# A change to a kernel

A Trainium2 kernel in raw Bass. Each change is traced through the code before it is run; then its result is given, and at the end why.

## The inputs

From the reference program:

~~~python
kernel_name = 'mk_gnn_preln_d1_gnn_r8_b2c915'
_drawn_inputs = setup_inputs
def setup_inputs(seed: int=0):
    np.random.seed(seed)
    _w = jnp.asarray
    def _rec_inputs():
        import jax
        import jax.numpy as jnp
        _gk = jax.random.key(seed)
        x = -0.000202 + 1 * jax.random.normal(jax.random.fold_in(_gk, 1), (6250, 128), jnp.float32)
        src = jax.random.randint(jax.random.fold_in(_gk, 2), (100000,), 0, 6250, jnp.int32)
        dst = jax.random.randint(jax.random.fold_in(_gk, 3), (100000,), 0, 6250, jnp.int32)
        _o = jnp.argsort(dst, stable=True)
        src = src[_o]
        dst = dst[_o]
        edge_attr_128 = 9.41057e-06 + 1 * jax.random.normal(jax.random.fold_in(_gk, 11), (100000, 128), jnp.float32)
        return (x, src, dst, edge_attr_128)
    x, src, dst, edge_attr_128 = _rec_inputs()
    def _L0_gnn_setup():
        import jax, jax.numpy as jnp
        import numpy as np
        ALPHA = 0.2
        N_NODES = 6250
        N_EDGES = 200000
        IN_F = 128
        OUT_F = 128
        key = jax.random.key(seed)
        k1, k2, k3, k4, k5 = jax.random.split(key, 5)
        x = jax.random.normal(k1, (N_NODES, IN_F), dtype=jnp.float32)
        edge = jax.random.randint(k2, (2, N_EDGES), 0, N_NODES, dtype=jnp.int64)
        edge_embed = jax.random.normal(k3, (N_EDGES, OUT_F), dtype=jnp.float32)
        a = jax.random.normal(k4, (OUT_F, IN_F + OUT_F), dtype=jnp.float32) * (1.414 * np.sqrt(2.0 / (OUT_F + IN_F + OUT_F)))
        a_2 = jax.random.normal(k5, (1, OUT_F), dtype=jnp.float32) * (1.414 * np.sqrt(2.0 / (1 + OUT_F)))
        return {'x': x, 'edge': edge, 'edge_embed': edge_embed, 'a': a, 'a_2': a_2}
    _L0_gnn_all = _L0_gnn_setup()
    _L0_gnn_in = {k: v for k, v in _L0_gnn_all.items() if k in ('a', 'a_2')}
    del _L0_gnn_all
    return {'x': x, 'src': src, 'dst': dst, 'edge_attr_128': edge_attr_128, 'L0_gnn_a': _L0_gnn_in['a'], 'L0_gnn_a_2': _L0_gnn_in['a_2']}
def setup_inputs(seed=0):
    import zlib
    import numpy as np
    out = dict(_drawn_inputs(seed))
    spreads = {}
    factors = {}
    for name, (base, spread) in spreads.items():
        noise = np.random.default_rng([zlib.crc32(name.encode()), seed]).standard_normal(out[name].shape)
        drawn = base * np.exp(spread * noise) if base else spread * noise
        out[name] = jnp.asarray(drawn.astype(out[name].dtype))
    for name, factor in factors.items():
        out[name] = (out[name] * factor).astype(out[name].dtype)
    return out
~~~

## The kernel

This version passes the check below. Parts that the changes do not touch are left out, as marked.

~~~python
from contextlib import ExitStack
import numpy as np
import concourse.bass as bass
from concourse import mybir
ALU = mybir.AluOpType
ACT = mybir.ActivationFunctionType
F32 = mybir.dt.float32
BF16 = mybir.dt.bfloat16
I16 = mybir.dt.int16
I32 = mybir.dt.int32
U32 = mybir.dt.uint32
AX_X = mybir.AxisListType.X
ENGINE = mybir.EngineType
P = 128
NODES, EDGES, FEAT = 6250, 100000, 128
# ... lines 16 to 18 left out
WINDOWS = -(-NODES // P)
BUCKETS = WINDOWS + 1
# ... lines 21 to 23 left out
GT = 8
RG = 7
RT = GT * RG
ROUNDS = -(-(COLS + 1) // RT)
TILES = ROUNDS * RT
GROUPS = ROUNDS * RG
LAST_FULL = COLS - (GROUPS - 1) * GT
CHUNKS = [2, 4, 4, 3, 1]
assert sum(CHUNKS) == ROUNDS and RT >= BUCKETS - 1
FIRST = [sum(CHUNKS[:c]) for c in range(len(CHUNKS))]
STEP_ROUND = [FIRST[c] + c for c in range(len(CHUNKS))]
STEP_ROUNDS = ROUNDS + len(CHUNKS)
STEPS = STEP_ROUNDS * RG
MAXT = max(CHUNKS) * RT
SLOTS = 2 * RG
ROW = FEAT + 4
PROB, PLACE = FEAT, FEAT + 1
SPAN = 9
BB = 5
DVE_HALF, DVE_BUFS, ACT_BUFS = 25, 3, 2
# ... lines 44 to 46 left out
BACKS = RG
# ... lines 48 to 51 left out
NO_CHECK = "the table's entries are clamped on chip"
FETCH = 5
AHEAD = 3
# ... lines 55 to 65 stand in the diff
def blocks_scores(entry):
    return entry[0] in ("scan", "rank") or (entry[0] == "table" and entry[1] > 0)
def fed_by(entry):
    what, *at = entry
    if what == "feed":
        return at[0], at[1]
# ... lines 72 to 77 stand in the diff
        if blocks_scores(entry):
            sorted_since = True
        groups = fed_by(entry)
        if groups:
            if sorted_since and last is not None:
                late.add(groups[0])
            sorted_since, last = False, groups
    return late
LATE = late_lookups()
def stretches(c, r0, r1, g0):
    cuts = {r0, r1} | {r for r in (r1 - 1, CHUNKS[c]) if r0 < r < r1}
    if (c == 0 and r0 == 0) or g0 in LATE:
# ... lines 90 to 92 left out
def run_feeds(engine, g0, n, feed_group):
    lo, hi = g0 + (g0 in LATE), g0 + n - 1
    if lo > g0 and n > 1:
        feed_group(g0)
    if hi - lo > 1:
        with engine.Fori(lo, hi) as g:
            feed_group(g)
    elif hi > lo:
        feed_group(lo)
    feed_group(hi)
def run_pairs(engine, c, r0, r1, g0, per, step, feed_group):
    after = {(j + 1) * RG // per - 1: j for j in range(per)}
    for lo, hi in stretches(c, r0, r1, g0):
# ... lines 106 to 119 left out
def gnn_kernel(nc, x, src, edge_attr, a, a_2, out):
    ctx = ExitStack()
    with ctx:
# ... lines 123 to 129 left out
        feed = sb("feed", [P, SLOTS * GT * ROW], F32)
        back = sb("back", [P, BACKS * GT * ROW], F32)
        acc = sb("acc", [P, (BUCKETS + SPAN - 1) * ROW], F32)
        table = sb("table", [65, STEPS * GT], I32)
# ... lines 134 to 141 left out
        bucket = sb("bucket", [P, TILES], BF16)
        dest = sb("dest", [P, SLOTS * GT], U32)
        junk = sb("junk", [P, GT, P], BF16)
# ... lines 145 to 147 left out
        node_w = sb("node_w", [P, FEAT], F32)
        A2T = sb("A2T", [P, FEAT], F32)
        A1w = sb("A1w", [P, FEAT], F32)
        ident = sb("ident", [P, P], F32)
# ... lines 152 to 174 left out
        score = inv
# ... lines 176 to 179 left out
        hot, count = sorting[:, 0:BUCKETS * MAXT], sorting[:, BUCKETS * MAXT:]
        picked = sb("picked", [P, BB * MAXT], F32)
# ... lines 182 to 191 left out
        stats = feed[:, (SLOTS * GT - 3) * ROW:(SLOTS * GT - 3) * ROW + 6 * WINDOWS]
        psum = ctx.enter_context(nc.psum_tensor("psum", [P, 8 * 512], F32))
        psum_sets = psum[:, 0:6 * 512].rearrange("p (s b f) -> p s b f", s=2, b=3)
        SCORES = 6
        SUMS, SHIFTS, BEFORE, FIRST_TILE = 0, 400, 450, 504
        CONSTS, EDGE_W, NUMBERS, LANES, ZERO = 7, 0, FEAT, 192, 192 + P
        assert FEAT + BUCKETS <= LANES
        assert SUMS + MAXT + RT <= SHIFTS and BEFORE + BUCKETS < FIRST_TILE < 512
        def ranks(c, lo, n, rows=P):
            return bank(5 if c == 0 else SCORES, lo, n, rows)
        def bank(b, lo, n, rows=P):
            return psum[0:rows, b * 512 + lo:b * 512 + lo + n]
        names = """a_loaded src_loaded pool_set released landed fed vec hots_done ends_done shift_done picks_done picks_added counted_done shifts_done shifts_added
            bases_done first_done started_done pairs_done table_done place_made placeT_done placeT_copied place_stored
# ... lines 206 to 219 stand in the diff
        place_sem = [sem(f"place{k}") for k in range(RG)]
        filled = [sem(f"filled{c}") for c in range(len(CHUNKS))]
        scattered = [sem(f"scattered{k}") for k in range(RG)]
        back_sem = [sem(f"back{k}") for k in range(RG)]
        feed_g = feed[:, :].rearrange("p (g r) -> p g r", r=GT * ROW)
        back_g = back[:, :].rearrange("p (g r) -> p g r", r=GT * ROW)
# ... lines 226 to 232 stand in the diff
        def own_rows(w, n):
            return self_early[:, w:w + n, :] if w < SELF_EARLY else self_late[:, w - SELF_EARLY:w - SELF_EARLY + n, :]
# ... lines 235 to 240 left out
        LAST_WIN, LAST_OUT = (BUCKETS - 1) * ROW, 5 * 512 + (PER_BANK - 1) * (FEAT + 1)
        def load_values(engine, S, what, n, most):
            _, vals = nc.values_load_multi_w_load_instructions(
                table[what:what + 1, bass.ds(S * GT, n)], engines=[engine],
# ... lines 245 to 248 left out
        LAST = len(CHUNKS) - 1
        FINAL_LOADS = (WINDOWS - 1) // X_PART + 1 + 2
        LAST_STEP = STEP_ROUND[LAST] * RG
# ... lines 252 to 258 stand in the diff
            return feed_g[:, bass.ds(slot, 1), :].rearrange("p g (u r) -> p (g u) r", r=ROW)
        FILL_AHEAD = 7
        for c in range(1, len(CHUNKS)):
            for r in range(FIRST[c], FIRST[c] + CHUNKS[c]):
                assert r >= ROUNDS - 2 or r + FILL_AHEAD >= STEP_ROUND[c] + CHUNKS[c] + 1
        block = ctx.enter_context(nc.Block())
        @block.sync
        def _(sp):
# ... lines 267 to 269 left out
            def load_places(g, k):
                rows = places[bass.ds(g * GT, GT), :].rearrange("(a t) p -> a (t p)", a=1)
                sp.dma_start(place_rows[:, bass.ds(g % PLACE_BUFS, 1), :].rearrange("p a n -> p (a n)"),
                             rows.to_broadcast([P, GT * P])).then_inc(place_sem[k], 16)
# ... lines 274 to 277 left out
            for n, (dst, part) in enumerate(x_windows(acc_w)):
                if dst.shape[0] < P:
                    sp.wait_ge(pool_set, 3)
                sp.dma_start(dst, part).then_inc(x_sem[n], 16)
            def fill(r, c):
                sp.dma_start(ordered_g[bass.ds(r * RG, RG), :, :].rearrange("g p r -> p g r"),
                             empty[:, :, :].to_broadcast([P, RG, GT * ROW])).then_inc(filled[c], 16)
# ... lines 285 to 343 left out
            for k in range(RG):
# ... lines 345 to 349 left out
                else:
                    last = feed_g[:, slot, :].rearrange("p (u r) -> p u r", r=ROW)
# ... lines 352 to 354 left out
                    sp.dma_start(last[0:TAIL, LAST_FULL, 0:FEAT], edge_attr[COLS * P:EDGES, :]).then_inc(load_sem[k], 16)
                    sp.wait_ge(load_sem[k], 16 * (r + 3))
            sp.wait_ge(table_done, len(CHUNKS))
            sp.wait_ge(self_saved, 16)
            for dst, part in x_windows(fin_x):
                sp.dma_start(dst, part).then_inc(final_loaded, 16)
# ... lines 361 to 364 left out
            def start_chunk(c):
                for k in range(RG):
                    sp.wait_ge(scattered[k], 16 * scatters(k, FIRST[c] + CHUNKS[c]))
                for q in range(FETCH):
                    S = STEP_ROUND[c] * RG + q
                    sp.wait_ge(step_done, S - RG + 1)
# ... lines 371 to 382 left out
        def _(pool):
            pool.memset(src_row[:, COLS:TILES], WINDOWS * P).then_inc(pool_set, 1)
            pool.memset(acc_w[:, :, FEAT:ROW], 0.0).then_inc(pool_set, 1)
            pool.memset(acc_w[:, WINDOWS - 1, 0:FEAT], 0.0).then_inc(pool_set, 1)
# ... lines 387 to 393 left out
            pool.memset(ident[:, :], 0.0).then_inc(pool_set, 1)
# ... lines 395 to 406 left out
            for m in (ident, ident_bf):
                pool.affine_select(out=m[:, :], in_=m[:, :], compare_op=ALU.not_equal, fill=1.0, base=0,
                                   pattern=[[-1, P]], channel_multiplier=1).then_inc(pool_set, 1)
            pool.iota(pair_no[:, :], [[1, MAXT + RT]], base=0, channel_multiplier=0,
                      allow_small_or_imprecise_dtypes=True).then_inc(pool_set, 1)
            pool.iota(psum_set[:, 0:(MAXT + RT) // (2 * GT) * 2 * GT], [[0, (MAXT + RT) // (2 * GT)], [3 * 512, 2], [0, GT]],
                      base=0, channel_multiplier=0, allow_small_or_imprecise_dtypes=True).then_inc(pool_set, 1)
            pool.iota(psum_set[:, (MAXT + RT) // (2 * GT) * 2 * GT:], [[3 * 512, (GT + (MAXT + RT) % (2 * GT)) // GT], [0, GT]],
                      base=0, channel_multiplier=0, allow_small_or_imprecise_dtypes=True).then_inc(pool_set, 1)
            tags = feed[:, :].rearrange("p (n r) -> p n r", r=ROW)
# ... lines 417 to 438 stand in the diff
                        ).then_inc(scattered[k], 16)
            for c in range(len(CHUNKS)):
                pool.wait_ge(filled[c], 16 * (CHUNKS[c] + 1))
                lo, hi = FIRST[c], FIRST[c] + CHUNKS[c]
                if c == 0 or hi - lo < 3:
                    for r in range(lo, hi):
                        scatter_round(r, r % 2)
                else:
                    if lo % 2:
                        scatter_round(lo, 1)
                    with pool.Fori((lo + 1) // 2, hi // 2) as i:
# ... lines 450 to 454 left out
            for n in range(1, FIN_UNITS, 2):
                at = slice(NW * n, NW * n + NW)
                pool.wait_ge(self_scaled, n // 2 * NW + NW)
                pool.tensor_tensor(fin_x[:, at, :], fin_x[:, at, :], own_rows(at.start, NW), ALU.add).then_inc(pool_added, 1)
        @block.scalar
        def _(act):
# ... lines 461 to 467 left out
            act.copy(A1w[:, :], bank(SCORES, 128, P)).then_inc(weights_copied, 1)
            act.copy(A2T[:, :], bank(SCORES, 256, P)).then_inc(weights_copied, 1)
            act.copy(a2_wide, bank(SCORES, 384, P)).then_inc(weights_copied, 1)
            act.wait_ge(weights_step, 2)
            act.copy(node_w[:, :], bank(SCORES, 0, P)).then_inc(weights_copied, 1)
# ... lines 473 to 476 left out
            def node_relu():
                act.wait_ge(var_done, 1)
                act.activation(rstd[:, :], moments[:, :, 1], ACT.Sqrt, bias=eps_col[:, :]).then_inc(std_done, 1)
# ... lines 480 to 488 stand in the diff
                def save(n):
                    at = windows_of(n)
                    act.wait_ge(self_done, n + 1)
                    act.copy(acc_w[:, at, 0:FEAT], bank(2 + n % 2, 0, (at.stop - at.start) * P).rearrange("p (k f) -> p k f", f=P))\
                       .then_inc(self_copied, 1)
                act.wait_ge(dots_done, WINDOWS)
# ... lines 495 to 505 left out
                act.dma_start(self_part, acc[:, 0:WINDOWS * ROW]).then_inc(self_saved, 16)
            def scale_rows(g):
# ... lines 508 to 511 left out
                act.activation(tags[:, :, PLACE], place16[:, bass.ds(g * GT, GT)], ACT.Copy).then_inc(tagged, 1)
                act.activation(dest[:, bass.ds((g % SLOTS) * GT, GT)], src_row[:, bass.ds(g * GT, GT)], ACT.Copy)
                act.wait_ge(prob_done, g + 1)
# ... lines 515 to 520 stand in the diff
                    scale_rows(g - 1)
                if isinstance(g, int) and (g == GROUPS - 1 or g + 1 in LATE):
                    scale_rows(g)
            def shift_chunk(c):
                tiles = CHUNKS[c] * RT
# ... lines 526 to 532 stand in the diff
                                   scale=shift[:, b:b + 1]).then_inc(shifts_done, 1)
            def read_back(S, k):
                act.dma_start(back_g[:, k:k + 1, :],
                              ordered_g[bass.ds(S, 1), :, :].rearrange("g p r -> p g r")).then_inc(back_sem[k], 16)
            def start_chunk(c):
                if 0 < c < LAST - 1:
                    act.wait_ge(step_done, STEP_ROUND[c] * RG - RG + FETCH)
                for q in range(RG):
                    act.wait_ge(scattered[q], 16 * scatters(q, FIRST[c] + CHUNKS[c]))
# ... lines 542 to 544 left out
            def step(c, r, k):
                S = step_no(c, r, k)
                if not isinstance(S, int) or S >= 2:
                    act.wait_ge(step_done, S - 1)
# ... lines 549 to 555 left out
                if not isinstance(S, int) or S > 0:
                    act.wait_ge(act_hot, S)
                tags = back_g[:, k, :].rearrange("p (u r) -> p u r", r=ROW)
                n, mine = dve_hots(c), GT - dve_hots(c)
                for u in range(n, GT):
                    v = u - n
                    act.activation(apart[:, v * P:(v + 1) * P], lanes[:, :], ACT.Abs, bias=tags[:, u, PLACE:PLACE + 1],
                                   scale=-1.0).then_inc(apart_done, 1)
                act.wait_ge(apart_done, aparts(c, S) + mine)
                u0 = hot_buffer(k) * GT
                act.activation(hots[:, u0 + n:u0 + GT, :].rearrange("p u n -> p (u n)"), apart[:, 0:mine * P], ACT.Relu,
                               bias=1.0, scale=-1.0).then_inc(act_hot, 1)
                if c == LAST and LAST_STEP + ADD_LAG <= S:
                    act.wait_ge(acc_done, S - ADD_LAG + 1)
                    act.copy(psum_sets[:, S % 2, 1:, 0:PER_BANK * (FEAT + 1)],
                             empty[:, 0, 0:2 * PER_BANK * (FEAT + 1)].rearrange("p (b f) -> p b f", b=2)).then_inc(rest_cleared, 1)
            for what, *at in PLAN:
                if what == "stats":
# ... lines 574 to 583 stand in the diff
                    run_pairs(act, *at, step, feed_group)
            for n in range(FIN_UNITS):
                cnt = min(WINDOWS, NW * n + NW) - NW * n
                act.wait_ge(scaledT_done, n + 1)
                act.copy(last_T[:, n % 2, 0:cnt, :].rearrange("p k f -> p (k f)"), bank(n % 2, 0, cnt * P)).then_inc(scaledT_copied, 1)
# ... lines 589 to 591 left out
                if n + 1 < FIN_UNITS and n % 2 == 0:
                    for w in range(NW * n + NW, NW * n + 2 * NW):
                        act.activation(own_rows(w, 1)[:, 0, :], own_rows(w, 1)[:, 0, :], ACT.Copy,
                                       scale=kept[:, w:w + 1]).then_inc(self_scaled, 1)
        @block.tensor
        def _(pe):
# ... lines 598 to 605 left out
            pe.transpose(bank(SCORES, 128, P), a_sb[:, 0:FEAT], ident[:, :])
            pe.transpose(bank(SCORES, 256, P), a_sb[:, FEAT:2 * FEAT], ident[:, :])
            pe.matmul(bank(SCORES, 384, P), a2_row, ones_row, start=True, stop=True).then_inc(weights_step, 1)
            pe.wait_ge(weights_copied, 3)
# ... lines 610 to 612 left out
            def rank_sums(c):
                pe.wait_ge(ends_done, c + 1)
                pe.matmul(ranks(c, SHIFTS, BUCKETS), below[:, :], ends[:, 1:BUCKETS + 1], start=True, stop=False)
                pe.matmul(ranks(c, SHIFTS, BUCKETS), above[:, :], ends[:, 0:BUCKETS], start=False, stop=True)
                pe.matmul(ranks(c, BEFORE, BUCKETS + 1), ones_bf[:, :], ends[:, :], start=True, stop=True)\
                  .then_inc(shift_done, 1)
            def first_tiles(c):
# ... lines 620 to 632 stand in the diff
                    k, a = b % DVE_BUFS, DVE_BUFS + b % ACT_BUFS
# ... lines 634 to 645 stand in the diff
                              start=b == DVE_HALF, stop=False, skip_group_check=True)
            def table_sums(c):
                npairs = CHUNKS[c] * RT + RT
                pe.wait_ge(ranked, c + 1)
                pe.wait_ge(started_done, c + 1)
                pe.matmul(ranks(c, SUMS, npairs, 65), ones_bf[0:BUCKETS, 0:65], started[:, 0:npairs],
                          start=True, stop=True).then_inc(pairs_done, 1)
            def self_products():
                def product(n):
# ... lines 655 to 657 left out
                    for k in range(min(WINDOWS, NW * n + NW) - NW * n):
                        last = pe.matmul(bank(2 + n % 2, k * P, P), last_T[:, n % 2, k, :], A1w[:, :], start=True, stop=True)
                    last.then_inc(self_done, 1)
                pe.wait_ge(relu_done, WINDOWS)
                for n in range(FIN_UNITS):
                    if n >= 2:
                        pe.wait_ge(selfT_copied, n - 1)
                    for k, w in enumerate(range(NW * n, min(WINDOWS, NW * n + NW))):
                        last = pe.transpose(bank(n % 2, k * P, P), acc_w[:, w, 0:FEAT], ident[:, :])
                    last.then_inc(selfT_done, 1)
# ... lines 668 to 670 left out
            def look_up(g):
                pe.wait_ge(place_hot_done, g + 1)
                for u in range(GT):
                    for part in range(3):
                        last = pe.matmul(bank(SCORES, u * BUCKETS, BUCKETS), place_hot[:, u * P:(u + 1) * P],
                                         score_parts[:, part, :], start=part == 0, stop=part == 2)
                last.then_inc(node_scores, 1)
            def feed_group(g):
                if not isinstance(g, int) or (g < GROUPS - 1 and g + 1 not in LATE):
                    look_up(g + 1)
            ahead = {}
            def step(c, r, k):
                S = step_no(c, r, k)
                outs = ahead.pop(k) if k > 0 else load_values(ENGINE.PE, S, PRODUCT, GT, LAST_OUT)
                if not isinstance(S, int) or S >= 2:
                    pe.wait_ge(acc_done, S - 1)
                if isinstance(S, int) and S == 0:
                    pe.wait_ge(rest_zero, 1)
                if c == LAST - 1:
                    pe.wait_ge(first_cleared, S - STEP_ROUND[c] * RG + 1)
# ... lines 691 to 693 left out
                for u in range(GT):
                    if u == 0:
                        pe.wait_ge(dve_hot, S + 1)
                        if c == LAST and S >= LAST_STEP + ADD_LAG:
                            pe.wait_ge(rest_cleared, S - ADD_LAG - LAST_STEP + 1)
                    if u == dve_hots(c):
                        pe.wait_ge(act_hot, S + 1)
# ... lines 701 to 703 left out
                    n = (k * GT + u) * ROW
                    last = pe.matmul(psum[:, bass.ds(outs[u], FEAT + 1)], hots[:, hot_buffer(k) * GT + u, :],
                                     back[:, n:n + FEAT + 1], start=False, stop=u == GT - 1,
                                     skip_group_check=True)
                last.then_inc(step_done, 1)
            read_out = None
            for what, *at in PLAN:
                groups = fed_by((what, *at))
# ... lines 712 to 714 left out
                    look_up(groups[0])
                if what == "scan":
# ... lines 717 to 728 stand in the diff
                    read_out = table_done, at[0] + 1
                elif what == "nodes":
                    pe.wait_ge(parts_done, 1)
                    look_up(0)
# ... lines 733 to 739 stand in the diff
                    run_pairs(pe, *at, step, feed_group)
            pe.wait_ge(acc_done, STEPS)
            def last_products(n):
                pe.wait_ge(scaledT_copied, n + 1)
                if n >= 2:
                    pe.wait_ge(result_done, NW * (n - 1))
                for k in range(min(WINDOWS, NW * n + NW) - NW * n):
                    last = pe.matmul(bank(2 + n % 2, k * P, P), last_T[:, n % 2, k, :], A2T[:, :], start=True, stop=True)
                last.then_inc(out_ready, 1)
            for n in range(FIN_UNITS):
                if n >= 2:
                    pe.wait_ge(scaledT_copied, n - 1)
                for k, w in enumerate(range(NW * n, min(WINDOWS, NW * n + NW))):
                    last = pe.transpose(bank(n % 2, k * P, P), acc_w[:, w, 0:FEAT], ident[:, :])
                last.then_inc(scaledT_done, 1)
# ... lines 755 to 758 left out
        def _(dve):
# ... lines 760 to 766 left out
            tmp = picked[:, 0:TILES].bitcast(I32)
            done(dve.tensor_scalar(tmp, src_row[:, :], 7, None, ALU.arith_shift_right))
            done(dve.tensor_copy(bucket[:, :], tmp))
            done(dve.tensor_scalar(tmp, src_row[:, :], P - 1, None, ALU.bitwise_and))
            dve.tensor_copy(place_bf, tmp).then_inc(place_made, 1)
            dve.tensor_copy(place16[:, :], tmp).then_inc(vec, 1)
# ... lines 773 to 797 stand in the diff
                before = ranks(c, BEFORE, BUCKETS + 1)
                done(dve.tensor_copy(rows_before[:, :], before))
                done(dve.scalar_tensor_tensor(out=window_tiles_i[:, :], in0=before[:, 1:], scalar=float(P - 1),
# ... lines 801 to 806 left out
                done(dve.scalar_tensor_tensor(out=tiles_to[:, :], in0=tiles_before[:, :], scalar=float(P),
                                              in1=rows_before[:, 0:BUCKETS], op0=ALU.mult, op1=ALU.subtract))
                dve.scalar_tensor_tensor(out=shift[:, :], in0=ranks(c, SHIFTS, BUCKETS), scalar=-1.0, in1=tiles_to[:, :],
                                         op0=ALU.add, op1=ALU.add).then_inc(bases_done, 1)
# ... lines 811 to 827 stand in the diff
                dve.tensor_scalar(pa, ri, low + mid, low + mid, ALU.arith_shift_right, ALU.logical_shift_left)\
                   .then_inc(vec, 1)
# ... lines 830 to 835 left out
                done(dve.tensor_scalar(src_row[:, t0:t0 + tiles], pa, float(STEP_ROUND[c] * RT * P), None, ALU.add))
                dve.sem_inc(ranked, 1)
            def table_chunk(c):
                tiles = CHUNKS[c] * RT
                dve.wait_ge(pool_set, 21)
                npairs = tiles + RT
# ... lines 842 to 852 left out
                dve.tensor_scalar(adds[:, :, 0], steps[ADD:ADD + 1, :, 0], row, None, ALU.mult).then_inc(vec, 1)
                dve.tensor_scalar(adds[:, :, 1], passed[ADD:ADD + 1, :, GT - 1], row, None, ALU.mult).then_inc(vec, 1)
# ... lines 855 to 866 left out
            def node_stats():
                dve.wait_ge(pool_set, 24)
                for w in range(WINDOWS):
                    if w % X_PART == 0:
                        dve.wait_ge(x_sem[w // X_PART], 16)
                    dve.bn_stats(stats[:, w * 6:(w + 1) * 6], acc[:, w * ROW:w * ROW + FEAT]).then_inc(stats_done, 1)
                dve.wait_ge(stats_done, WINDOWS)
                both = stats.rearrange("p (w s) -> p w s", s=6)
# ... lines 875 to 880 left out
                done(dve.tensor_scalar(mean, mean, -0.5, None, ALU.mult))
                done(dve.tensor_scalar(half_gap, half_gap, 0.5, None, ALU.mult))
                done(dve.tensor_tensor(half_gap, half_gap, half_gap, ALU.mult))
                dve.scalar_tensor_tensor(out=var, in0=var, scalar=1.0 / FEAT, in1=half_gap, op0=ALU.mult,
                                         op1=ALU.add).then_inc(var_done, 1)
# ... lines 886 to 891 stand in the diff
                done(dve.tensor_copy(score_parts[:, 0, 0:WINDOWS], full))
                done(dve.tensor_tensor(rest, full, score_parts[:, 0, 0:WINDOWS], ALU.subtract))
# ... lines 894 to 900 stand in the diff
                                  lane[:, :], None, ALU.is_equal).then_inc(place_hot_done, 1)
                shape = [P, GT, BUCKETS]
                dve.tensor_tensor(window_hot[:, :, :],
                                  bank(CONSTS, NUMBERS, BUCKETS).rearrange("p (a w) -> p a w", a=1).to_broadcast(shape),
                                  bucket[:, bass.ds(g * GT, GT)].rearrange("p (t a) -> p t a", a=1).to_broadcast(shape),
                                  ALU.is_equal).then_inc(window_hot_done, 1)
                for u in range(GT):
                    dve.scalar_tensor_tensor(out=junk[:, u, :],
# ... lines 909 to 914 stand in the diff
                dve.tensor_tensor(chosen[:, :, 0:BUCKETS],
                                  bank(SCORES, 0, GT * BUCKETS).rearrange("p (t w) -> p t w", w=BUCKETS),
                                  window_hot[:, :, :], ALU.mult).then_inc(chosen_done, 1)
                dve.wait_ge(chosen_done, g + 1)
                dve.wait_ge(edge_dots, (g + 1) * GT)
                if not isinstance(g, int) or g > 0:
# ... lines 921 to 923 left out
                if not isinstance(g, int) or g > 1:
                    dve.wait_ge(prob_done, g - 1)
# ... lines 926 to 935 stand in the diff
                new = psum_sets[:, bass.ds(S % 2, 1), :, 0:PER_BANK * (FEAT + 1)]\
                    .rearrange("p s b (w f) -> p (s b) w f", w=PER_BANK)
                def wait():
                    dve.wait_ge(step_done, S + 1)
                    if not isinstance(S, int) or S > 0:
                        dve.wait_ge(acc_done, S)
                if others is None:
                    wait()
                    dve.tensor_tensor(sums, sums, new, ALU.add).then_inc(acc_done, 1)
                    return
                with dve.If(others >= PER_BANK * ROW):
# ... lines 947 to 949 left out
                    dve.tensor_copy(new[:, 1:], bank(CONSTS, ZERO, 1).rearrange("p (b f) -> p b f", b=1)
                                    .to_broadcast([P, 2, PER_BANK * (FEAT + 1)]).rearrange("p b (w f) -> p b w f", w=PER_BANK))
                wait()
                dve.tensor_tensor(sums[:, 0], sums[:, 0], new[:, 0], ALU.add).then_inc(acc_done, 1)
# ... lines 954 to 958 left out
            def step(c, r, k):
                S = step_no(c, r, k)
                lag = not isinstance(S, int) or S >= ADD_LAG
                if isinstance(S, int) and S == 0:
                    dve.wait_ge(self_saved, 16)
                    dve.memset(psum_sets[:, :, 1:, 0:PER_BANK * (FEAT + 1)], 0.0).then_inc(rest_zero, 1)
                    dve.memset(acc[:, :], 0.0).then_inc(acc_zero, 1)
# ... lines 966 to 968 left out
                if c == LAST - 1:
                    dve.wait_ge(acc_done, S - ADD_LAG + 1)
                    dve.tensor_copy(psum_sets[:, bass.ds(S % 2, 1), 0, 0:PER_BANK * (FEAT + 1)],
                                    bank(CONSTS, ZERO, 1).rearrange("p (b f) -> p b f", b=1).to_broadcast([P, 1, PER_BANK * (FEAT + 1)]))\
                       .then_inc(first_cleared, 1)
# ... lines 974 to 976 left out
                tags = back_g[:, k, :].rearrange("p (u r) -> p u r", r=ROW)
                dve.tensor_tensor(hots[:, u0:u0 + n, :],
                                  bank(CONSTS, LANES, P).rearrange("p (a n) -> p a n", a=1).to_broadcast(shape),
                                  tags[:, 0:n, PLACE:PLACE + 1].to_broadcast(shape),
# ... lines 981 to 987 stand in the diff
                    if at[0] == 0:
                        dve.wait_ge(consts_done, 3)
                        start_group(0)
                    rank_chunk(at[0])
                elif what == "table":
                    table_chunk(at[0])
                elif what == "stats":
# ... lines 995 to 1000 stand in the diff
                    run_pairs(dve, *at, step, feed_group)
            for S in range(STEPS - ADD_LAG, STEPS):
                add_back(S)
            dve.wait_ge(acc_done, STEPS)
            total = acc_w[:, 0:WINDOWS, PROB]
            done(dve.tensor_scalar(denom[:, :], total, 0.0, TINY, ALU.is_equal, ALU.mult))
            done(dve.tensor_tensor(denom[:, :], denom[:, :], total, ALU.add))
            dve.reciprocal(inv[:, :], denom[:, :]).then_inc(inv_done, 1)
            dve.wait_ge(inv_done, 1)
            done(dve.tensor_tensor(kept[:, :], total, inv[:, :], ALU.mult))
            dve.tensor_tensor(kept[:, :], kept[:, :], rstd[:, :], ALU.mult).then_inc(kept_done, 1)
            dve.wait_ge(kept_done, 1)
            dve.wait_ge(final_loaded, 16 * FINAL_LOADS)
            def add_self(n):
                for w in range(NW * n, min(WINDOWS, NW * n + NW)):
                    dve.scalar_tensor_tensor(out=fin_x[:, w, :], in0=own_rows(w, 1)[:, 0, :], scalar=kept[:, w:w + 1],
                                             in1=fin_x[:, w, :], op0=ALU.mult, op1=ALU.add).then_inc(self_added, 1)
            def result(n):
                dve.wait_ge(out_ready, n + 1)
                for k, w in enumerate(range(NW * n, min(WINDOWS, NW * n + NW))):
                    if n % 2:
                        dve.wait_ge(pool_added, n // 2 + 1)
                    else:
                        dve.wait_ge(self_added, w - NW * (n // 2) + 1)
                    dve.scalar_tensor_tensor(out=fin_x[:, w, :], in0=bank(2 + n % 2, k * P, P), scalar=inv[:, w:w + 1],
                                             in1=fin_x[:, w, :], op0=ALU.mult, op1=ALU.add).then_inc(result_done, 1)
# ... lines 1027 to 1047 left out
~~~

## The check

Each version is built for the chip and then run in the instruction-level simulator with its race detector on. The run must end, and the outputs must be finite and agree with the reference within bounds. A version can fail by a data race, a semaphore race, a deadlock, NaN or inf, wrong values, a read of memory that it has not written, or a refusal by the build. The simulator fills memory that was never written with NaN and refuses most reads of bytes that still belong to an earlier tile. The race detector takes semaphore waits and drains, with what follows from them, as order. Queue order serves between TensorE's matmuls and transposes, except in the row-tile case below; on another engine it does not order a compute instruction's write after an earlier compute instruction's read, whatever the distance. It also counts as data races, when nothing orders them, two engines on one PSUM bank and 32-partition quadrant, reads included; two matmuls from different row tiles of one tiling mode into one bank and quadrant; and two Pool instructions in which different Q7 cores both read or both write the same 16 partitions, the cores being counted from each operand's start partition. A wait on an engine's compute instruction covers its earlier compute instructions. Most reads of SBUF or PSUM bytes last written under another tensor's name are refused, padding included.

## Change 1, to the kernel above

~~~diff
--- before.py
+++ after.py
@@ -55,11 +55,13 @@
 PLACE_BUFS = 4
 BLOCKS = -(-TILES // P)
 PLAN = [
-    ("count", 0), ("stats",), ("scan", 0), ("rank", 0), ("nodes",), ("feed", 0, 2), ("table", 0), ("feed", 2, 6), ("self",),
-    ("count", 1), ("scan", 1), ("feed", 8, 3), ("rank", 1), ("feed", 11, 3), ("table", 1), ("feed", 14, 7),
-    ("pairs", 0, 0, 3, 21, 4), ("count", 2), ("scan", 2), ("feed", 33, 5), ("rank", 2), ("table", 2), ("feed", 38, 13),
-    ("pairs", 1, 0, 2, 51, 4), ("count", 3), ("scan", 3), ("feed", 59, 3), ("rank", 3), ("table", 3), ("pairs", 1, 2, 5, 62, 4),
-    ("count", 4), ("scan", 4), ("feed", 74, 2), ("rank", 4), ("table", 4), ("feed", 76, 3),
+    ("count", 0), ("stats",), ("scan", 0), ("rank", 0), ("nodes",), ("feed", 0, 2), ("table", 0), ("feed", 2, 3),
+    ("feed", 5, 4, "count", 1), ("self",), ("scan", 1), ("feed", 9, 3, "mask", 1), ("rank", 1), ("feed", 12, 2), ("table", 1), ("feed", 14, 7),
+    ("pairs", 0, 0, 3, 21, 4), ("feed", 33, 4, "count", 2), ("scan", 2), ("feed", 37, 3, "mask", 2), ("rank", 2), ("table", 2),
+    ("feed", 40, 11),
+    ("pairs", 1, 0, 2, 51, 4), ("feed", 59, 4, "count", 3), ("scan", 3), ("feed", 63, 2, "mask", 3), ("rank", 3), ("table", 3),
+    ("pairs", 1, 2, 4, 65, 4), ("feed", 73, 2, "count", 4), ("scan", 4), ("feed", 75, 2, "mask", 4), ("rank", 4), ("table", 4),
+    ("pairs", 1, 4, 5, 77, 2),
     ("pairs", 2, 0, 4, 79, 4), ("pairs", 2, 4, 5, 95, 3),
     ("pairs", 3, 0, 4, 98, 0), ("pairs", 4, 0, 2, 98, 0),
 ]
@@ -72,6 +74,12 @@
     if what == "pairs" and at[4]:
         return at[3], (at[2] - at[1]) * at[4]
     return None
+def mask_parts(c):
+    for what, *at in PLAN:
+        if what == "feed" and at[2:] == ["mask", c]:
+            return GT * at[1]
+    return 1
+MASK_PARTS = [mask_parts(c) for c in range(len(CHUNKS))]
 def late_lookups():
     late, sorted_since, last = set(), False, None
     for entry in PLAN:
@@ -206,14 +214,14 @@
             weights_step weights_copied consts_done stats_done mean_done var_done std_done rstd_done
             self_done self_copied self_saved parts_done acc_zero
             edge_dots place_hot_done window_hot_done chosen_done zed_done node_scores leaky_done prob_done tagged
-            dve_hot apart_done act_hot step_done rest_cleared first_cleared ranked relu_done terms_done dots_done selfT_done selfT_copied self_scaled pool_added rest_zero acc_done inv_done scaledT_done scaledT_copied
+            dve_hot apart_done act_hot step_done rest_cleared first_cleared ranked relu_done dots_done first_rows selfT_done selfT_copied self_scaled pool_added rest_zero acc_done inv_done scaledT_done scaledT_copied
             out_ready self_added result_done final_loaded kept_done stored""".split()
         (a_loaded, src_loaded, pool_set, released, landed, fed, vec, hots_done, ends_done, shift_done, picks_done, picks_added, counted_done, shifts_done, shifts_added,
          bases_done, first_done, started_done, pairs_done, table_done, place_made, placeT_done, placeT_copied, place_stored,
          weights_step, weights_copied, consts_done, stats_done, mean_done, var_done, std_done, rstd_done,
          self_done, self_copied, self_saved, parts_done, acc_zero,
          edge_dots, place_hot_done, window_hot_done, chosen_done, zed_done, node_scores, leaky_done, prob_done, tagged,
-         dve_hot, apart_done, act_hot, step_done, rest_cleared, first_cleared, ranked, relu_done, terms_done, dots_done, selfT_done, selfT_copied, self_scaled, pool_added, rest_zero, acc_done, inv_done, scaledT_done, scaledT_copied,
+         dve_hot, apart_done, act_hot, step_done, rest_cleared, first_cleared, ranked, relu_done, dots_done, first_rows, selfT_done, selfT_copied, self_scaled, pool_added, rest_zero, acc_done, inv_done, scaledT_done, scaledT_copied,
          out_ready, self_added, result_done, final_loaded, kept_done, stored) = (sem(n) for n in names)
         x_sem = [sem(f"x{n}") for n in range((WINDOWS - 1) // X_PART + 1)]
         load_sem = [sem(f"load{k}") for k in range(RG)]
@@ -226,7 +234,7 @@
         edge_cols = edge_attr[0:COLS * P, :].rearrange("(p t) f -> p t f", t=COLS)
         ordered_g = ordered.rearrange("(g p u) r -> g p (u r)", p=P, u=GT)
         acc_w = acc[:, :].rearrange("p (w r) -> p w r", r=ROW)
-        node_terms = back[:, 0:WINDOWS * FEAT].rearrange("p (w f) -> p w f", f=FEAT)
+        node_terms = back[:, 0:WINDOWS * FEAT // 2].bitcast(BF16).rearrange("p (w f) -> p w f", f=FEAT)
         fin_x = sorting[:, 0:2 * WINDOWS * FEAT].bitcast(F32).rearrange("p (w f) -> p w f", f=FEAT)
         self_early = sorting[:, 2 * WINDOWS * FEAT:2 * (WINDOWS + SELF_EARLY) * FEAT].bitcast(F32).rearrange("p (w f) -> p w f", f=FEAT)
         self_late = feed[:, 0:(WINDOWS - SELF_EARLY) * FEAT].rearrange("p (w f) -> p w f", f=FEAT)
@@ -252,7 +260,9 @@
         def aparts(c, S):
             return (S - STEP_ROUND[c] * RG) * (GT - dve_hots(c)) + STEP_ROUND[c] * RG * (GT - dve_hots(0))
         def picks_before(c):
-            return c and BUCKETS + (c - 1) * DVE_HALF
+            return c * DVE_HALF
+        def masks_to(c):
+            return sum(MASK_PARTS[:c + 1])
         def scatters(k, rounds):
             return GT * rounds - (GT - LAST_TILES if rounds == ROUNDS and k == RG - 1 else 0)
         def row_tags(slot):
@@ -417,22 +427,21 @@
             pool.memset(tags[:, :, FEAT:ROW], 0.0).then_inc(pool_set, 1)
             pool.iota(lanes[:, :], [[1, P]], base=0, channel_multiplier=0,
                       allow_small_or_imprecise_dtypes=True).then_inc(pool_set, 1)
-            pool.wait_ge(weights_copied, 4)
-            for i in range(WINDOWS // RG):
-                at = slice(RG * i, RG * i + RG)
-                pool.wait_ge(relu_done, RG * (i + 1))
-                pool.tensor_tensor(node_terms[:, at, :], acc_w[:, at, 0:FEAT],
-                                   node_w[:, :].rearrange("p (a f) -> p a f", a=1).to_broadcast([P, RG, FEAT]),
-                                   ALU.mult).then_inc(terms_done, 1)
             def scatter_round(r, parity):
                 for k in range(RG):
                     slot = parity * RG + k
-                    pool.wait_ge(fed, r * RG + k + 1)
+                    first = isinstance(r, int) and r == 0 and k == 0
+                    if not first:
+                        pool.wait_ge(fed, r * RG + k + 1)
                     if not isinstance(r, int) or r > 0:
                         pool.wait_ge(scattered[k], r * (16 * GT))
                     pool.sem_inc(released, 1)
                     for u in range(LAST_TILES if isinstance(r, int) and r == ROUNDS - 1 and k == RG - 1 else GT):
                         n = slot * GT + u
+                        if first and u < GT - 1:
+                            pool.wait_ge(first_rows, u + 1)
+                        elif first:
+                            pool.wait_ge(fed, 1)
                         pool.indirect_dma_start(
                             out=ordered, out_offset=bass.IndirectOffsetOnAxis(ap=dest[:, n:n + 1], axis=0),
                             in_=feed[:, n * ROW:(n + 1) * ROW], in_offset=None,
@@ -480,9 +489,6 @@
                 for w in range(WINDOWS):
                     act.activation(acc[:, w * ROW:w * ROW + FEAT], acc[:, w * ROW:w * ROW + FEAT], ACT.Relu,
                                    bias=moments[:, w, 0:1]).then_inc(relu_done, 1)
-                for w in range(WINDOWS):
-                    act.wait_ge(terms_done, w // RG + 1)
-                    act.activation(node_terms[:, w, :], node_terms[:, w, :], ACT.Copy, accum_out=score[:, w:w + 1]).then_inc(dots_done, 1)
             def windows_of(n):
                 return slice(NW * n, min(WINDOWS, NW * n + NW))
             def self_rows():
@@ -515,6 +521,8 @@
                 for u in range(GT):
                     emb = tags[:, u, 0:FEAT]
                     last = act.activation(emb, emb, ACT.Copy, scale=tags[:, u, PROB:PROB + 1])
+                    if isinstance(g, int) and g == 0 and u < GT - 1:
+                        last.then_inc(first_rows, 1)
                 last.then_inc(fed, 1)
             def feed_group(g):
                 if not isinstance(g, int) or (g > 0 and g not in LATE):
@@ -526,7 +534,7 @@
                 act.wait_ge(hots_done, (c + 1) * BUCKETS)
                 act.wait_ge(bases_done, c + 1)
                 for j in range(DVE_HALF):
-                    b, k, n = DVE_HALF + j, DVE_BUFS + j % ACT_BUFS, (c - 1) * DVE_HALF + j
+                    b, k, n = DVE_HALF + j, DVE_BUFS + j % ACT_BUFS, c * DVE_HALF + j
                     if j >= ACT_BUFS:
                         act.wait_ge(shifts_added, n - ACT_BUFS + 1)
                     act.activation(picked[:, k * tiles:(k + 1) * tiles], hot[:, b * tiles:(b + 1) * tiles], ACT.Copy,
@@ -574,10 +582,10 @@
                     node_relu()
                 elif what == "self":
                     self_rows()
-                elif what == "rank" and at[0] > 0:
+                elif what == "rank":
                     shift_chunk(at[0])
                 elif what == "feed":
-                    run_feeds(act, *at, feed_group)
+                    run_feeds(act, *at[:2], feed_group)
                 elif what == "pairs":
                     if at[1] == 0:
                         start_chunk(at[0])
@@ -620,13 +628,6 @@
                 pe.wait_ge(bases_done, c + 1)
                 pe.matmul(ranks(c, FIRST_TILE, 1, BUCKETS), tiles_before[0:1, :], ident[0:1, 0:1], start=True, stop=True)\
                   .then_inc(first_done, 1)
-            def pick_sums(i):
-                tiles = CHUNKS[0] * RT
-                for k in range(BB):
-                    pe.wait_ge(picks_done, i * BB + k + 1)
-                    pe.matmul(ranks(0, SUMS, tiles), ident[:, :], picked[:, k * tiles:(k + 1) * tiles],
-                              start=i == 0 and k == 0, stop=k == BB - 1, skip_group_check=True)\
-                      .then_inc(picks_added, 1)
             def half_sums(c):
                 tiles = CHUNKS[c] * RT
                 for b in range(DVE_HALF):
@@ -634,12 +635,12 @@
                     pe.wait_ge(picks_done, picks_before(c) + b + 1)
                     pe.matmul(ranks(c, SUMS, tiles), ident[:, :], picked[:, k * tiles:(k + 1) * tiles],
                               start=False, stop=False, skip_group_check=True).then_inc(picks_added, 1)
-                    pe.wait_ge(shifts_done, (c - 1) * DVE_HALF + b + 1)
+                    pe.wait_ge(shifts_done, picks_before(c) + b + 1)
                     pe.matmul(ranks(c, SUMS, tiles), ident[:, :], picked[:, a * tiles:(a + 1) * tiles],
                               start=False, stop=b == DVE_HALF - 1, skip_group_check=True).then_inc(shifts_added, 1)
             def count_sums(c):
                 tiles = CHUNKS[c] * RT
-                pe.wait_ge(counted_done, c)
+                pe.wait_ge(counted_done, masks_to(c))
                 pe.wait_ge(picks_done, picks_before(c) + 1)
                 for b in range(DVE_HALF, BUCKETS):
                     pe.matmul(ranks(c, SUMS, tiles), ident_bf[:, :], count[:, b * tiles:(b + 1) * tiles],
@@ -717,12 +718,8 @@
                     rank_sums(at[0])
                 elif what == "rank":
                     first_tiles(at[0])
-                    if at[0] == 0:
-                        for i in range(BUCKETS // BB):
-                            pick_sums(i)
-                    else:
-                        count_sums(at[0])
-                        half_sums(at[0])
+                    count_sums(at[0])
+                    half_sums(at[0])
                     read_out = ranked, at[0] + 1
                 elif what == "table":
                     table_sums(at[0])
@@ -733,7 +730,7 @@
                 elif what == "self":
                     self_products()
                 elif what == "feed":
-                    run_feeds(pe, *at, feed_group)
+                    run_feeds(pe, *at[:2], feed_group)
                 elif what == "pairs":
                     if at[1] == 0:
                         pe.wait_ge(table_done, at[0] + 1)
@@ -773,25 +770,28 @@
             made[0] += 1
             dve.wait_ge(vec, made[0])
             dve.wait_ge(place_made, 1)
-            def count_chunk(c):
+            def count_bucket(c, b):
                 t0, tiles = FIRST[c] * RT, CHUNKS[c] * RT
-                for b in range(BUCKETS):
-                    dve.tensor_scalar(hot[:, b * tiles:(b + 1) * tiles], bucket[:, t0:t0 + tiles], float(b), None,
-                                      ALU.is_equal).then_inc(hots_done, 1)
-                dve.wait_ge(hots_done, (c + 1) * BUCKETS)
+                dve.tensor_scalar(hot[:, b * tiles:(b + 1) * tiles], bucket[:, t0:t0 + tiles], float(b), None,
+                                  ALU.is_equal).then_inc(hots_done, 1)
             def scan_chunk(c):
                 tiles = CHUNKS[c] * RT
                 flat = BUCKETS * tiles
+                dve.wait_ge(hots_done, (c + 1) * BUCKETS)
                 none = bank(CONSTS, ZERO, 1).to_broadcast([P, flat]) if c > 0 else hot[:, 0:flat]
                 done(dve.tensor_tensor_scan(count[:, 0:flat], hot[:, 0:flat], none, 0.0, ALU.add, ALU.max))
                 by_bucket = count[:, 0:flat].rearrange("p (b t) -> p b t", t=tiles)
                 if c == 0:
                     dve.wait_ge(pool_set, 16)
                 dve.tensor_copy(ends[:, 1:BUCKETS + 1], by_bucket[:, :, tiles - 1]).then_inc(ends_done, 1)
-                if c > 0:
-                    dve.wait_ge(ends_done, c + 1)
-                    half = slice(DVE_HALF * tiles, flat)
-                    dve.tensor_tensor(count[:, half], count[:, half], hot[:, half], ALU.mult).then_inc(counted_done, 1)
+                dve.wait_ge(ends_done, c + 1)
+                if c == 0:
+                    mask_counts(0, 0)
+            def mask_counts(c, part):
+                tiles = CHUNKS[c] * RT
+                lo, n = DVE_HALF * tiles, (BUCKETS - DVE_HALF) * tiles
+                at = slice(lo + n * part // MASK_PARTS[c], lo + n * (part + 1) // MASK_PARTS[c])
+                dve.tensor_tensor(count[:, at], count[:, at], hot[:, at], ALU.mult).then_inc(counted_done, 1)
             def rank_chunk(c):
                 t0, tiles = FIRST[c] * RT, CHUNKS[c] * RT
                 dve.wait_ge(shift_done, c + 1)
@@ -811,17 +811,15 @@
                 dve.wait_ge(bases_done, c + 1)
                 dve.wait_ge(first_done, c + 1)
                 done(dve.tensor_copy(first_tile[:, :], ranks(c, FIRST_TILE, 1, BUCKETS)))
-                count_of, bufs = (BUCKETS, BB) if c == 0 else (DVE_HALF, DVE_BUFS)
-                for b in range(count_of):
-                    n, k, at = picks_before(c) + b, b % bufs, slice(b * tiles, (b + 1) * tiles)
-                    if b >= bufs:
-                        dve.wait_ge(picks_added, n - bufs + 1)
+                for b in range(DVE_HALF):
+                    n, k, at = picks_before(c) + b, b % DVE_BUFS, slice(b * tiles, (b + 1) * tiles)
+                    if b >= DVE_BUFS:
+                        dve.wait_ge(picks_added, n - DVE_BUFS + 1)
                     dve.scalar_tensor_tensor(out=picked[:, k * tiles:(k + 1) * tiles], in0=count[:, at],
                                              scalar=shift[:, b:b + 1], in1=hot[:, at],
                                              op0=ALU.add, op1=ALU.mult).then_inc(picks_done, 1)
                 dve.wait_ge(picks_added, picks_before(c + 1))
-                if c > 0:
-                    dve.wait_ge(shifts_added, c * DVE_HALF)
+                dve.wait_ge(shifts_added, picks_before(c + 1))
                 ri, pa, pb, pc = (v[:, 0:tiles] for v in (rank_i, part_a, part_b, part_c))
                 done(dve.tensor_copy(ri, ranks(c, SUMS, tiles)))
                 low, mid = (P - 1).bit_length(), (GT - 1).bit_length()
@@ -886,6 +884,12 @@
                 dve.wait_ge(std_done, 1)
                 dve.reciprocal(rstd[:, :], rstd[:, :]).then_inc(rstd_done, 1)
             def nodes():
+                dve.wait_ge(weights_copied, 4)
+                dve.wait_ge(relu_done, WINDOWS)
+                for w in range(WINDOWS):
+                    dve.scalar_tensor_tensor(out=node_terms[:, w, :], in0=acc[:, w * ROW:w * ROW + FEAT], scalar=1.0,
+                                             in1=node_w[:, :], op0=ALU.mult, op1=ALU.mult,
+                                             accum_out=score[:, w:w + 1]).then_inc(dots_done, 1)
                 dve.wait_ge(dots_done, WINDOWS)
                 full, rest = score[:, :], score_rest[:, 0:WINDOWS]
                 done(dve.tensor_tensor(full, full, rstd[:, :], ALU.mult))
@@ -894,7 +898,7 @@
                 done(dve.tensor_copy(score_parts[:, 1, 0:WINDOWS], rest))
                 done(dve.tensor_tensor(rest, rest, score_parts[:, 1, 0:WINDOWS], ALU.subtract))
                 dve.tensor_copy(score_parts[:, 2, 0:WINDOWS], rest).then_inc(parts_done, 1)
-            def start_group(g):
+            def start_group(g, aside=None):
                 slot = g % SLOTS
                 dve.wait_ge(landed, g + 1)
                 dve.tensor_scalar(place_hot[:, :], place_rows[:, bass.ds(g % PLACE_BUFS, 1), :].rearrange("p a n -> p (a n)"),
@@ -909,6 +913,8 @@
                                              in0=feed[:, bass.ds((slot * GT + u) * ROW, FEAT)],
                                              scalar=1.0, in1=bank(CONSTS, EDGE_W, FEAT), op0=ALU.mult, op1=ALU.mult,
                                              accum_out=chosen[:, u, BUCKETS:BUCKETS + 1]).then_inc(edge_dots, 1)
+                    if aside:
+                        aside(u)
             def end_group(g):
                 dve.wait_ge(node_scores, g + 1)
                 dve.wait_ge(window_hot_done, g + 1)
@@ -926,10 +932,20 @@
                 dve.scalar_tensor_tensor(out=leaky[:, bass.ds(g % 2, 1), :].rearrange("p a t -> p (a t)"),
                                          in0=zed[:, :], scalar=SLOPE, in1=zed[:, :],
                                          op0=ALU.mult, op1=ALU.max).then_inc(leaky_done, 1)
-            def feed_group(g):
+            def feed_group(g, aside=None):
                 end_group(g)
                 if not isinstance(g, int) or g < GROUPS - 1:
-                    start_group(g + 1)
+                    start_group(g + 1, aside)
+            def feed_and_sort(g0, n, what, c):
+                for j in range(n):
+                    def aside(u):
+                        part = j * GT + u
+                        if what == "mask":
+                            mask_counts(c, part)
+                        else:
+                            for b in range(BUCKETS * part // (GT * n), BUCKETS * (part + 1) // (GT * n)):
+                                count_bucket(c, b)
+                    feed_group(g0 + j, aside)
             def add_step(S, first_win, others):
                 sums = acc[:, bass.ds(first_win, SPAN * ROW)]\
                     .rearrange("p (b w r) -> p b w r", b=SPAN // PER_BANK, w=PER_BANK)[:, :, :, 0:FEAT + 1]
@@ -981,7 +997,8 @@
                                   ALU.is_equal).then_inc(dve_hot, 1)
             for what, *at in PLAN:
                 if what == "count":
-                    count_chunk(at[0])
+                    for b in range(BUCKETS):
+                        count_bucket(at[0], b)
                 elif what == "scan":
                     scan_chunk(at[0])
                 elif what == "rank":
@@ -995,6 +1012,8 @@
                     node_stats()
                 elif what == "nodes":
                     nodes()
+                elif what == "feed" and len(at) > 2:
+                    feed_and_sort(*at)
                 elif what == "feed":
                     run_feeds(dve, *at, feed_group)
                 elif what == "pairs":
~~~

### Trace

1. Diff, in order:
 - PLAN: new feed/count/mask split; chunk 1 pairs split at rounds 2 and 4.
 - MASK_PARTS added.
 - `terms_done` leaves, `first_rows` enters (semaphore count unchanged).
 - `node_terms` becomes a BF16 view of `back`.
 - `picks_before` becomes 25c; `masks_to` is new.
 - Pool: node products removed; the first group scatters row by row.
 - ACT: score accumulation removed, `first_rows` increments added, `shift_chunk` also runs for chunk 0.
 - PE: `pick_sums` removed; `count_sums`/`half_sums` serve every chunk.
 - DVE: `count_bucket`, `mask_counts`, 25 picks for every chunk, node dots, `aside`, `feed_and_sort`.

2. Does PLAN still feed every group once? WINDOWS=49, BUCKETS=50, RT=56, ROUNDS=14, GROUPS=98. Feeds and pairs give 0-1, 2-4, 5-8, 9-11, 12-13, 14-20, 21-32, 33-36, 37-39, 40-50, 51-58, 59-62, 63-64, 65-72, 73-74, 75-76, 77-78, 79-94, 95-97: all 98. Chunk 1 starts at group 14, after rank 1; chunk 2 at 42, after rank 2; chunk 3 at 70, after rank 3; chunk 4 at 91, after rank 4. Steps of chunk 1 need groups below 42 and begin after 50; those of chunk 2 need 70 and begin after 78; those of chunk 3 need 91 and begin after 97. Nothing waits on a later feed.

3. LATE becomes {9, 12, 14, 37, 40, 63, 65, 75, 77}. Each group before one must be handled as a Python int, for `g + 1 in LATE`. The groups before are 8, 11, 13, 36, 39, 62, 64, 74 and 76. Each is the last of a "feed" entry, where `feed_group(hi)` gets an int. The one-round entry (4,5,77,2) gives cuts {4,5}; `after` is {2:0, 6:1}. The late cut's line is left out, but 65 takes the form that 62 had. Closed as far as printed.

4. Argument forms. `fed_by` takes `at[0], at[1]`. ACT and PE pass `*at[:2]`; DVE branches on `len(at) > 2` before the plain feed. ACT and PE run in Fori some of the groups that DVE unrolls, and semaphore values depend only on g. `feed_and_sort` calls `feed_group` in order, and start_group(g+1) always runs, because g never reaches 97 there. Every `aside` is called, eight per group.

5. Do asides cover everything? Count 1: n=4, 32 parts, `50*part//32` to `50*(part+1)//32`, from bucket 0 to 50. Count 4: n=2, 16 parts, again 0 to 50. MASK_PARTS = [1, 24, 24, 16, 16]; part 0 starts at 25*tiles and part 23 ends at 50*tiles. `masks_to(1)`=25, and counted_done is then 1+24=25. Correct.

6. Does a mask in place race with its neighbours? `done(...scan...)` orders the scan before it, and `dve.wait_ge(ends_done, c + 1)` orders the `ends` read, for chunk 0 too. Parts are disjoint. Picks read only `count` below 25*tiles, unmasked. PE reads the upper half after `counted_done`.

7. Overwriting `hot` for chunk c+1. Its readers are scan, masks, picks and ACT's shifts. `rank_chunk` waits on `picks_added` and `shifts_added` at 25(c+1). Those PE matmuls waited on picks_done, counted_done and shifts_done, covering the DVE and ACT reads, and come after PE's `count` reads. The next count comes later on DVE.

8. Chunk 0 arithmetic: picks give (count+shift)*hot for buckets 0-24; PE adds masked count for 25-49 and ACT adds shift*hot. The total is what 50 picks gave. Counts up to 112 are exact in BF16. `start=b==DVE_HALF` opens the sum, and later matmuls accumulate. The first `picks_done` wait keeps PE off bank 5 until DVE has copied `first_tile` out of it. The table sums come after `ranked`.

9. `picked` in chunk 0: ACT writes slots 3 and 4, columns 336-559, inside the old `tmp` (0-783). DVE's reads of `tmp` precede `bases_done`, on which ACT waits, and an increment on a compute instruction covers its engine's earlier compute instructions. Reuse waits `shifts_added` at n-1: j=2 waits 1; j=24 waits 23. Chunk 1's first slots, of 224 columns, follow the rank 0 drain through bases_done 2. `ident_bf`, used early by count_sums(0), is reached through DVE's `pool_set` 24 and then `ends_done`.

10. Can rank 0 hang? ACT reaches shift_chunk(0) after node_relu, which needs only DVE's stats, earlier in DVE's order. DVE's picks need PE's additions; PE's half_sums alternate picks and shifts; ACT needs shifts_added two behind. Each has a preceding supplier. No cycle.

11. Node scores: DVE waits weights_copied 4 and relu_done 49, reads acc and node_w, and writes `node_terms` columns 0-3135 of back in fp32 terms (back has 7392); BF16 out with an fp32 accumulator is the form that `junk` uses. `dots_done` 49 is awaited before score is read. Is the `rstd` read ordered after its reciprocal? scan 0's `done` waits on a later DVE instruction, covering it. ACT's overwriting of acc still waits `dots_done`. The Trainium skill's VectorE page says that the DRAIN does not make a same-engine read-after-write safe, so the semaphore is what counts here.

12. `back` is refilled by read_back after scatters, which follow fed, prob_done and then DVE's nodes. Ordered.

13. The row-wise first scatter. run_feeds(0,2) calls feed_group(0) and feed_group(1) as ints, so scale_rows(0) sees int 0 and posts first_rows 1 to 7. Pool waits u+1 for rows 0-6 and `fed` 1 for row 7. The ACT increment also covers the earlier `dest` and PLACE writes, and PROB precedes the scaling that reads it. Other rows are disjoint.

14. `released` now reaches 1 without fed. In general it marks group g-7's slot as free; for r=0 no slot was used. The stats alias lies in slot 13, whose release by that pattern is the seventh, still behind fed 7. The SP lines that load slot 13 are left out. `filled[0]` still precedes it.

15. SP's fin_x load into `sorting` waits for table_done 5, which now comes before chunk 1's last round. Last readers of hot and count lie in rank 4 and, through `started`, in table 4, before table_done 5. Fine.

16. PSUM bank 6: lookups between scan and rank write columns 0-399, while SHIFTS starts at 400. rank_sums wait ends_done, after DVE's score reads of the preceding groups; the late lookup is held back.

17. No fault was found. The riskiest new access is ACT's chunk 0 write of `picked` and its read of `hot`, closed by `bases_done` and by `dve.wait_ge(shifts_added, picks_before(c + 1))`. The remaining doubt is in the unseen stretch and SP lines. The forecast is a pass.

Verdict before the run: it passes the check (chance of passing: 84 in 100).

### Result

The version passed the check. It also gave the right result on a Trainium2 chip.

## Why change 1 passed

A near version failed with a data race:

~~~text
RaceCondition: Single-core race (core 0)
WRITE(junk) without proper synchronization with prior op WRITE(junk) which is DVE instruction #167, but this WRITE is only synchronized with DVE instructions through #166.
Prior Instruction I-16787 : DVE TensorScalarPtr wait:S[relu_done]>=49 out=[dt.bfloat16@junk_set:[[1024, 128], [1, 128]], dt.float32@inv_set:[[49, 128], [1, 1]]] in=[dt.float32@acc_set:[[7656, 128], [1, 128]], 1, dt.float32@node_w_set:[[128, 128], [1, 128]]] op0=AluOpType.mult reverse0=False op1=AluOpType.mult reverse1=False apply_transpose=False is_tensor_scalar_addr=False is_scalar_tensor_tensor=True is_tensor_tensor_scan=False negate_second_output=False  update:S[dots_done]++1
[cut]
~~~

From that version to this one:

~~~diff
--- before.py
+++ after.py
@@ -235,4 +235,5 @@
         ordered_g = ordered.rearrange("(g p u) r -> g p (u r)", p=P, u=GT)
         acc_w = acc[:, :].rearrange("p (w r) -> p w r", r=ROW)
+        node_terms = back[:, 0:WINDOWS * FEAT // 2].bitcast(BF16).rearrange("p (w f) -> p w f", f=FEAT)
         fin_x = sorting[:, 0:2 * WINDOWS * FEAT].bitcast(F32).rearrange("p (w f) -> p w f", f=FEAT)
         self_early = sorting[:, 2 * WINDOWS * FEAT:2 * (WINDOWS + SELF_EARLY) * FEAT].bitcast(F32).rearrange("p (w f) -> p w f", f=FEAT)
@@ -887,5 +888,5 @@
                 dve.wait_ge(relu_done, WINDOWS)
                 for w in range(WINDOWS):
-                    dve.scalar_tensor_tensor(out=junk[:, w % GT, :], in0=acc[:, w * ROW:w * ROW + FEAT], scalar=1.0,
+                    dve.scalar_tensor_tensor(out=node_terms[:, w, :], in0=acc[:, w * ROW:w * ROW + FEAT], scalar=1.0,
                                              in1=node_w[:, :], op0=ALU.mult, op1=ALU.mult,
                                              accum_out=score[:, w:w + 1]).then_inc(dots_done, 1)
~~~

The easiest place to break was the new dots loop in `nodes()`: 49 DVE instructions, with a `dots_done` wait only after the loop. Each must write a full product tile besides its `accum_out`.

Here `out=node_terms[:, w, :]` gives window w its own 128 BF16 elements, 6272 in all. That is 3136 of the 7392 fp32 columns of `back`, so no element is written twice. `dve.wait_ge(dots_done, WINDOWS)` then precedes the read of `score`, and `read_back` overwrites `back` only after scatters that depend on `nodes()`.

The near version wrote `junk[:, w % GT, :]`. With GT = 8, window 8 returns to window 0's tile with no wait between. The message names two writes of `junk` and places the prior one on DVE. The prior one, I-16787, waits `relu_done` >= 49 and starts at the tile's beginning, which fits window 0. The later write is not printed; it is likely window 8.

The message supplies the rule: a second DVE write needs synchronization with the first, and queue order is not enough. In `start_group` the same reuse of `junk` is safe because `dve.wait_ge(edge_dots, (g + 1) * GT)` stands in `end_group`, before the next group starts.

The trace in hindsight. The forecast was right. Step 11 decided it, but only in part: it gave the range of `node_terms` and the `dots_done` wait, yet never asked whether the 49 unwaited writes overlap each other, which is the fault that the near version showed. Step 17 named another access, chunk 0's `picked` and `hot`, as the riskiest.



Steps 3, 14 and 16 rested partly on left-out lines: the stretch cuts, SP's loads of slot 13, and "the late lookup is held back". In step 9, `pool_set` 24 covering `ident_bf` also depends on increments that are left out. The pass settles these doubts for the simulator, and the chip run gave the right result.

To carry over. When a reduction moves to `accum_out` in an unwaited loop on DVE, check that the discarded main output also gets a distinct slice per trip, or that a wait on the earlier write stands before a slice is reused.
